# A change to a kernel

A Trainium2 kernel in raw Bass. Each change is traced through the code before it is run; then its result is given, and at the end why.

## The inputs

From the reference program:

~~~python
kernel_name = 'mk_cond_resid_d1_seqx_r2_324d77'
_drawn_inputs = setup_inputs
def setup_inputs(seed: int=0):
    np.random.seed(seed)
    _w = jnp.asarray
    def _rec_inputs():
        import jax
        import jax.numpy as jnp
        _rk = jax.random.key(seed)
        x = 7.22e-05 + 1 * jax.random.normal(jax.random.fold_in(_rk, 1), (16, 512, 1024), jnp.float32)
        _lenS = 512 - jax.random.randint(jax.random.fold_in(_rk, 7), (16,), 0, max(1, 512 // 4) + 1, jnp.int32)
        _lenS2 = 512 - jax.random.randint(jax.random.fold_in(_rk, 8), (16,), 0, max(1, 512 // 4) + 1, jnp.int32)
        cond_2048 = jax.random.bernoulli(jax.random.fold_in(_rk, 11), 0.5063, (16, 1024)).astype(jnp.float32)
        return (x, cond_2048)
    x, cond_2048 = _rec_inputs()
    def _L0_cond_setup():
        import jax, jax.numpy as jnp
        import numpy as np
        NH = 8
        NEG = -1e+30
        key = jax.random.key(seed)
        k1, k2, k3, k4 = jax.random.split(key, 4)
        B, D, T = (4, 512, 1024)
        x = jax.random.normal(k1, (B, D, T), dtype=jnp.float32)
        mask = jax.random.randint(k2, (B, T), 0, 2).astype(jnp.float32)
        lim = float(np.sqrt(6.0 / (D + D)))
        Wq = jax.random.uniform(k3, (D, D), dtype=jnp.float32, minval=-lim, maxval=lim)
        Wo = jax.random.uniform(k4, (D, D), dtype=jnp.float32, minval=-lim, maxval=lim)
        return {'x': x, 'mask': mask, 'Wq': Wq, 'Wo': Wo}
    _L0_cond_all = _L0_cond_setup()
    _L0_cond_in = {k: v for k, v in _L0_cond_all.items() if k in ('Wq', 'Wo')}
    del _L0_cond_all
    return {'x': x, 'cond_2048': cond_2048, 'L0_cond_Wq': _L0_cond_in['Wq'], 'L0_cond_Wo': _L0_cond_in['Wo']}
def setup_inputs(seed=0):
    import zlib
    import numpy as np
    out = dict(_drawn_inputs(seed))
    spreads = {}
    factors = {}
    for name, (base, spread) in spreads.items():
        noise = np.random.default_rng([zlib.crc32(name.encode()), seed]).standard_normal(out[name].shape)
        drawn = base * np.exp(spread * noise) if base else spread * noise
        out[name] = jnp.asarray(drawn.astype(out[name].dtype))
    for name, factor in factors.items():
        out[name] = (out[name] * factor).astype(out[name].dtype)
    return out
~~~

## The kernel

This version passes the check below. Parts that the changes do not touch are left out, as marked.

~~~python
from contextlib import ExitStack
import concourse.bass as bass
from concourse import mybir
P = 128
F32 = mybir.dt.float32
F32R = mybir.dt.float32r
BF16 = mybir.dt.bfloat16
F16 = mybir.dt.float16
I32 = mybir.dt.int32
ALU = mybir.AluOpType
ACT = mybir.ActivationFunctionType
AX = mybir.AxisListType
HEADS = 8
DK = 64
PAIRS = HEADS // 2
NEG = -1e30
SLOTS = 4
# ... lines 18 to 50 left out
STEPS_540 = [
    (0, ((0, 0, 270, 0), (1, 0, 242, 270))),
    (1, ((0, 270, 540, 0), (2, 0, 242, 270))),
    (None, ((4, 324, 540, 0),)),
    (2, ((1, 242, 540, 0), (3, 0, 176, 298))),
    (3, ((2, 242, 540, 0), (3, 176, 352, 298))),
# ... lines 57 to 84 stand in the diff
    (2, 0): [("gather", 0, 5), ("gather", 0, 6), ("scatter", -1, 0)], (2, 4): [("gather", 0, 7), ("gather", 0, 8)],
    (3, 0): [("gather", 0, 9), ("sum_tokens", 0, 5)], (3, 2): [("scatter", -1, 1)], (3, 4): [("scatter", -1, 2), ("sum_tokens", 0, 6)],
    (4, 0): [("sum_tokens", 0, 7), ("gather", 2, 0)], (4, 2): [("scatter", -1, 3)], (4, 4): [("sum_tokens", 0, 8), ("gather", 2, 1)],
# ... lines 88 to 90 left out
class Form:
    def __init__(self, name, NT, R, T, NP, NA, split, steps=()):
        self.name, self.NT, self.R, self.T = name, NT, R, T
# ... lines 94 to 103 left out
        self.in_place = bool(steps)
        self.SU = len(steps) if steps else 2 * NT
        pieces = [piece for _, group in steps for piece in group]
        self.spare_red = sum(len(steps[j][1]) for j in REDUCE_ORDER[:REDUCE_ORDER.index(SPARE) + 1]) if steps else 0
        self.max_ends = [max((i + 1 for i, piece in enumerate(piece for j in REDUCE_ORDER for piece in steps[j][1]) if piece[0] == k),
                             default=0) for k in range(NT)] if steps else []
        self.EU = len(pieces) if steps else 2 * NT
# ... lines 111 to 114 left out
    def rows(self, k):
        return self.RL if k == self.NTALL - 1 else self.R
def in_place_jobs(has_prev, has_next):
# ... lines 118 to 124 stand in the diff
            if has_prev or chunks is None or len(chunks) == 4:
                table[h, slot].append((0, name, arg, chunks))
# ... lines 127 to 138 stand in the diff
    return table
def misc_jobs(form, has_prev, has_next):
    NT = form.NT
    if form.in_place:
        return in_place_jobs(has_prev, has_next)
    table = {(h, k): [] for h in range(HEADS) for k in range(NT)}
    def whole(part, name, arg, at):
        table[at].append((part, name, arg, None))
    def in_chunks(name, arg, first, last):
        if first == last:
            table[first] += [(0, name, arg, (0, 1)), (1, name, arg, (2, 3))]
        else:
            table[first] += [(0, name, arg, (0,)), (1, name, arg, (1,))]
            table[last] += [(0, name, arg, (2,)), (1, name, arg, (3,))]
    if form.split:
        for h in range(HEADS):
            if h > 0 or has_prev:
                whole(1, "L", h - 1, (h, 2))
        for pair, places in V_STEPS.items():
            if pair < PAIRS or has_next:
                for i, (h, k, part) in enumerate(places):
                    whole(part, "V", (pair, i), (h, k))
        for first, last, name, arg in PAIR_STEPS:
            if (has_prev if name == "out" else name == "w" or arg[0] < PAIRS or has_next):
                in_chunks(name, arg, *(LAST_W_AT if name == "w" and not has_next else (first, last)))
# ... lines 164 to 173 left out
        for jobs in table.values():
# ... lines 175 to 195 left out
    for jobs in table.values():
        jobs.sort(key=lambda entry: entry[0])
    return table
def pool_jobs(form, has_prev, has_next, has_third):
    NT, NTAIL = form.NT, form.NTAIL
    table = {(h, k): [] for h in range(HEADS) for k in range(NT)}
    steps = list(table)
    if form.in_place:
        for at, jobs in IN_PLACE_POOL.items():
# ... lines 205 to 248 left out
def masked_at(form):
    return MASKED_AT if form.split else [(2, 4)]
def vector_jobs(form, has_prev, has_next):
    table = {(h, k, a): [] for h in range(HEADS) for k in range(form.NT) for a in range(2)}
    for h in range(HEADS):
        if h > 0 or has_prev:
            for quarter, at in enumerate(RECIPROCAL_AT if form.split else [(2, 1), (3, 0), (3, 1), (4, 0)]):
                table[(h, *at)].append(("reciprocal", quarter))
            for half, at in enumerate(SCALE_AT if form.split else [(4, 1), (4, 1)]):
                table[(h, *at)].append(("scale", half))
    if form.split:
        for at, pair in CTX_LOW_AT.items():
            if pair < PAIRS - 1 or has_prev:
                table[at].append(("ctx_low", pair))
        if not has_next:
            for k, at in enumerate(LAST_W_PART_AT):
                table[at].append(("w_part", k))
    return table
def front_jobs(form):
    if form.in_place:
        return ([("xT", k, -1) for k in range(form.NT)] + [("proj", (0, 0), 0), ("proj", (0, 1), 0)]
                + [("V", (0, 0), 0), ("V", (0, 1), 0), ("proj", (1, 0), 0), ("order", 1, 0), ("proj", (1, 1), 0)]
                + [("first", 0, 0)] + [("mT", (0, part), 0) for part in range(len(ROW_PARTS))])
    return ([("xT", k, -1) for k in range(form.NT)] + [("proj", (0, 0), 0), ("proj", (0, 1), 0)]
            + [("V", (0, 0), 0), ("V", (0, 1), 0), ("proj", (1, 0), 0)]
# ... lines 274 to 288 stand in the diff
        out = []
        for name, arg, back in jobs:
# ... lines 291 to 297 stand in the diff
    def give_table(table, ended):
        out, banks = {}, {}
        for step, jobs in table.items():
            out[step] = []
            for part, name, arg, chunks in jobs:
                before = None
                ends = chunks is None or chunks[-1] == 3
                if bankless(name):
# ... lines 306 to 312 stand in the diff
                    del banks[name, arg]
                out[step].append((part, name, arg, chunks, bank, before, ends))
        assert not banks
        return out, ended
    def one_later(ended):
        return [(bank, job and (job[0], job[1], job[2] - 1)) for bank, job in ended]
    front, ended = give_list(front_jobs(form), [(0, None), (1, None)])
    tables = []
    for b in range(batches):
        table, ended = give_table(misc_jobs(form, b > 0, b < batches - 1), ended if b == 0 else one_later(ended))
# ... lines 323 to 330 stand in the diff
def wait_alone(eng, sem, value, passed):
    if not isinstance(value, int) or value > 0:
        eng.wait_ge(sem, value)
        eng.sem_inc(passed, 1)
def attention_kernel(nc, x_rows, mask_t, wq, wqT, woT, out_rows, B, T, D):
    KD = D // P
# ... lines 337 to 339 left out
    SCALE = float(DK) ** -0.5
    with ExitStack() as ctx:
# ... lines 342 to 347 left out
        ST = [psum(f"scores{i}", [P, 512], F32) for i in range(3)]
        MX = [psum(f"max_scores{i}", [P, 512], F32) for i in range(2)]
# ... lines 350 to 365 left out
        wqT_loaded, loaded, mask_loaded, consts_made, iotas_made, consts_cast, mask_cast, counted, pos_step, pos_done, g_made, \
            g_kept, place_step, onehots_made, perm_made, idx_made, jidx_made, ops_cleared = sems.values()
# ... lines 368 to 371 left out
        exp_done, xT_kept, hi_done, v_kept = sem("exp_done"), sem("xT_kept"), sem("hi_done"), sem("v_kept")
# ... lines 373 to 377 left out
        ctx_done, xv_done, xsum_step, masks_made = sem("ctx_done"), sem("xv_done"), sem("xsum_step"), sem("masks_made")
# ... lines 379 to 499 left out
        def _(sp):
# ... lines 501 to 503 left out
            def body(f, t, plan):
                NT, R = f.NT, f.R
                def copy_operands(s, h):
                    slot, r0, stage = h % SLOTS, DK * (h % 2), (h // 2) % 2
# ... lines 508 to 536 left out
        def _(pool):
# ... lines 538 to 549 left out
            def body(f, t, plan):
# ... lines 551 to 580 left out
                def job(name, ahead, arg, b):
# ... lines 582 to 606 left out
                def add_tile(s, h, k):
# ... lines 608 to 614 left out
                    pool.wait_ge(exp_done, f.EU * s + f.tile_ends[k])
# ... lines 616 to 625 left out
                def batch(b, par, table, has_prev, has_next):
                    jobs = pool_jobs(f, has_prev, has_next, b + 2 < B)
# ... lines 628 to 653 left out
        def _(act):
            act.wait_ge(consts_made, 8)
            def body(f, t, plan):
# ... lines 657 to 681 left out
                def job(name, arg, bank, b, par):
# ... lines 683 to 711 left out
                    elif name == "V":
# ... lines 713 to 717 left out
                        nc.scalar.copy(t["V"][:R, g % 2, 4 * part:4 * part + n, :],
                                       MB[bank][:R, 0:n * P].rearrange("r (k c) -> r k c", k=n)).then_inc(v_kept, 1)
                def keep_sums(s, bank):
                    act.wait_ge(l_ready, s + 1)
                    at_least(act, ctx_done, s)
                    if f.in_place:
                        nc.scalar.activation(t["rsum"][:], MB[bank][:, 0:H], ACT.Ln, bias=tiny[:, 0:1]).then_inc(logs_done, 1)
                        act.wait_ge(logs_done, s + 1)
                        nc.scalar.activation(t["rsum"][:], t["rsum"][:], ACT.Exp, scale=-1.0).then_inc(rsum_done, 1)
                        return
                    nc.scalar.activation(t["rsum"][:], MB[bank][:, 0:H], ACT.Identity,
                                         bias=tiny[:, 0:1]).then_inc(rsum_done, 1)
                def row_part(h, part, s, bank):
                    act.wait_ge(mT_ready, 2 * s + part + 1)
                    at_least(act, s_ready, f.SU * (s - SLOTS + 1))
                    first, past = ROW_PARTS[part]
                    nc.scalar.copy(t["ops"][DK:DK + 1, h % SLOTS, OPX, R * first:R * past],
                                   MB[bank][0:1, 0:R * (past - first)]).then_inc(mrow_done, 1)
# ... lines 736 to 744 left out
                def ctx_high(b, pair):
                    act.wait_ge(ctx_done, HEADS * b + 2 * pair + 2)
# ... lines 747 to 765 left out
                for name, arg, bank, before in plan[0]:
# ... lines 767 to 770 left out
                    elif name not in ("order", "first"):
                        job(name, arg, bank, 0 if name in ("proj", "V") else -1, 1)
                    if f.split and (name, arg) == ("xT", NT - 1):
                        keep_G(1, MX[1])
                    if f.in_place and (name, arg) == ("V", (0, 0)):
                        keep_G(2, ST[1])
                    if f.in_place and (name, arg) == ("proj", (1, 0)):
                        keep_G(3, ST[2])
                if f.split and not f.in_place:
# ... lines 780 to 783 left out
                def exponentials(s, h, b, j, scores):
                    pieces = f.steps[j][1]
                    act.wait_ge(s_ready, f.SU * s + SCORE_ORDER.index(j) + 1)
                    for i, (k, q0, q1, c0) in enumerate(pieces):
# ... lines 788 to 791 left out
                        nc.scalar.activation(t["Pt"][:R, n % f.NP, q0:q1],
                                             scores[:R, c0:c0 + q1 - q0], ACT.Exp,
                                             bias=t["kbias"][:R, b, k:k + 1], scale=SCALE).then_inc(exp_done, 1)
                def batch_in_place(b, par, table, has_prev, has_next):
                    def finish(h, slot):
# ... lines 797 to 822 stand in the diff
                                elif has_prev:
# ... lines 824 to 832 stand in the diff
                        return
                    for h in range(HEADS):
                        s = HEADS * b + h
                        for k in range(NT):
# ... lines 837 to 844 left out
                            for half in range(2):
                                act.wait_ge(s_ready, 2 * n + half + 1)
                                nc.scalar.activation(t["Pt"][:R, (NT * s + k) % f.NP, half * H:half * H + H],
                                                     ST[(2 * (NT * h + k) + half) % 3][:R, 0:H], ACT.Exp,
                                                     bias=t["kbias"][:R, b, k:k + 1],
                                                     scale=SCALE).then_inc(exp_done, 1)
                            for part, name, arg, chunks, bank, before, ends in table[h, k]:
                                if not ends:
                                    continue
                                if name == "L":
                                    keep_sums(s - 1, bank)
                                elif name == "mT":
                                    max_row(arg, b, s + 1, bank)
                                elif name != "order":
                                    job(name, arg, bank, b, par)
                            if f.split and not has_prev and (h, k) in WO_HIGH_AT:
                                wo_high(WO_HIGH_AT.index((h, k)))
                            if f.split and (h, k) in CTX_HIGH_AT:
                                pair = CTX_HIGH_AT[h, k]
                                if pair < PAIRS - 1:
# ... lines 865 to 867 left out
                            if has_next and (h, k) in masked_at(f):
                                zero_masked(b + 1, masked_at(f).index((h, k)))
# ... lines 870 to 877 stand in the diff
            fitting_form(act, body)
        @block.vector
        def _(dve):
# ... lines 881 to 903 left out
            def body(f, t, plan):
# ... lines 905 to 986 left out
                def column_part(s, h, part):
                    first, past = ROW_PARTS[part]
                    dve.wait_ge(mx_red, f.EU * s + max(f.max_ends[first:past]))
# ... lines 990 to 994 left out
                def job(name, arg, bank, b, par, s):
# ... lines 996 to 1000 left out
                        nc.vector.tensor_tensor(t["L"][:, g % 2, cols], MB[bank][:, 0:H],
                                                t["H"][:, g % 2, cols].bitcast(F32), ALU.subtract).then_inc(lo_done, 1)
# ... lines 1003 to 1012 left out
                def reciprocal(s, quarter):
                    dve.wait_ge(rsum_done, s + 1)
                    cols = slice(H * quarter // 4, H * (quarter + 1) // 4)
                    nc.vector.reciprocal(t["rsum"][:, cols], t["rsum"][:, cols]).then_inc(recip_step, 1)
                def correct(s, bank):
                    dve.wait_ge(rsum_done, s + 1)
                    nc.vector.tensor_tensor(t["rtmp"][:], t["rsum"][:], MB[bank][:, 0:H], ALU.mult).then_inc(recip_step, 1)
                def normalize(s):
                    dve.wait_ge(recip_step, 2 * s + 1)
                    nc.vector.scalar_tensor_tensor(out=t["rsum"][:], in0=t["rtmp"][:], scalar=-2.0, in1=t["rsum"][:], op0=ALU.add,
                                                   op1=ALU.mult).then_inc(recip_step, 1)
                def ctx_low(b, pair):
                    dve.wait_ge(ctx_hi_done, PAIRS * b + pair + 1)
                    nc.vector.tensor_tensor(t["ctxT_lo"][:, pair, :], t["ctx"][:, pair % 2, :],
                                            t["ctxT"][:, pair, :].bitcast(F32), ALU.subtract).then_inc(ctx_lo_done, 1)
                def scale(s, h, b, par, half):
                    if half == 0:
                        dve.wait_ge(recip_step, (2 if f.in_place else 4) * (s + 1))
# ... lines 1031 to 1041 left out
                    if f.in_place:
# ... lines 1043 to 1045 left out
                        if half == 1:
                            last.then_inc(ctx_done, 1)
# ... lines 1048 to 1051 left out
                    if half == 1:
                        last.then_inc(ctx_done, 1)
                def alone(name, arg, b, par, h):
                    if name == "reciprocal":
                        reciprocal(HEADS * b + h, arg)
                    elif name == "scale":
                        if h < 0:
                            scale(HEADS * b + h, HEADS + h, b - 1, 1 - par, arg)
                        else:
                            scale(HEADS * b + h, h, b, par, arg)
                    elif name == "ctx_low":
                        ctx_low(b - 1 if arg == PAIRS - 1 else b, arg)
                    elif name == "w_part":
                        add_w_part(b, arg)
# ... lines 1066 to 1100 left out
                if f.in_place:
                    nc.vector.memset(t["mxp"][:, :, NT - 1, 2:3], -3e38).then_inc(pad_set, 1)
# ... lines 1103 to 1116 stand in the diff
                    if f.split and (name, arg) == ("xT", NT - 1):
                        move_tables()
                    if f.split and (name, arg) == ("proj", (0, 0)):
                        hot_tiles(t["late_hot_tile"])
                    if f.split and (name, arg) == ("proj", (0, 1)):
                        hot_row_of(1)
                if not f.in_place:
                    for m in range(2 * NT):
                        reduce_max(1, 1, m)
                def batch_in_place(b, par, table, has_prev, has_next):
                    def finish(h, slot, names):
# ... lines 1128 to 1134 stand in the diff
                        for j, step in enumerate(REDUCE_ORDER):
                            slot = SCORE_ORDER.index(step) + 1
                            if step != SPARE:
# ... lines 1138 to 1170 stand in the diff
                        return
                    extras = vector_jobs(f, has_prev, has_next)
                    late = []
                    for h in range(HEADS):
                        s = HEADS * b + h
                        for k in range(NT):
                            for a in range(2):
                                if h < HEADS - 2 or has_next:
                                    reduce_max(s + 2, h + 2, 2 * k + a)
                                done = [j for j in table[h, k] if j[1] in ("proj", "out", "xT", "order") and j[6]]
                                due = [j for j in done if j[0] == 0] if a == 1 else late
                                for part, name, arg, chunks, bank, before, ends in due:
                                    job(name, arg, bank, b, par, s - 1)
                                if a == 1:
                                    late = [j for j in done if j[0] == 1]
                                for name, arg in extras[h, k, a]:
                                    alone(name, arg, b, par, h - 1)
                                if f.split and not has_prev and a == 0 and (h, k) in HOT_ROW_AT:
                                    hot_row_of(2 + HOT_ROW_AT.index((h, k)))
                    assert not late
                def tail(jobs):
# ... lines 1192 to 1199 stand in the diff
                                alone("ctx_low", PAIRS - 1, B, B % 2, -1)
                    if f.split:
                        for k, bank in enumerate(MX + ST):
                            finish_last(k, bank)
                run_batches(dve, f, plan, batch, tail)
            fitting_form(dve, body)
        @block.tensor
        def _(pe):
# ... lines 1208 to 1216 left out
            def body(f, t, plan):
                NT, R, C, H, NTALL = f.NT, f.R, f.C, f.H, f.NTALL
                def order(b, bank, col):
# ... lines 1220 to 1263 left out
                def scores(s, s2, h, k):
# ... lines 1265 to 1268 left out
                    banks, count = [], 2 * NT * HEADS
# ... lines 1270 to 1279 left out
                def first_product(s, s4, h, j):
# ... lines 1281 to 1284 left out
                    at_least(pe, exp_done, f.EU * (s - 1) + f.step_ends[j])
# ... lines 1286 to 1300 left out
                def spare_piece(h, mb, both):
# ... lines 1302 to 1304 left out
                                            start=True, stop=not both)
                    if both:
# ... lines 1307 to 1317 stand in the diff
                                                    t["Pt"][:R, (NT * s + k) % f.NP, half_cols(half)],
                                                    start=(k == 0), stop=(k == NT - 1))
                        last.then_inc(pv_done, 1)
                def times_values(s, p, h, k):
                    if k == 0:
                        at_least(pe, ctx_done if f.split else ct_kept, s)
                        at_least(pe, v_kept, 2 * p + 2)
                        if f.split:
                            at_least(pe, mrow_done, min(s + 3, HEADS * B))
                    for half in range(2):
                        pe.wait_ge(exp_done, 2 * (NT * s + k) + half + 1)
                        last = nc.tensor.matmul(CT[DK * half:DK * half + DK, 0:H],
                                                t["V"][:R, (h // 2) % 2, k, DK * (h % 2):DK * (h % 2) + DK],
# ... lines 1331 to 1333 left out
                def bank_left(name, arg, b):
                    if name == "xT":
                        at_least(pe, xlo_done if f.split else xT_kept, NT * (b + 1) + arg + 1)
                    elif name == "xbar":
# ... lines 1338 to 1340 left out
                    elif name == "first":
# ... lines 1342 to 1370 left out
                def job(name, arg, bank, before, b, par, s, chunks=range(KD)):
# ... lines 1372 to 1398 left out
                    elif name == "proj":
                        g, half = arg
                        if chunks[0] == 0:
                            pe.wait_ge(xlo_done if f.split else xT_kept, NT * (b + g // PAIRS + 1))
# ... lines 1403 to 1407 left out
                    elif name == "V":
                        g, part = arg
                        pe.wait_ge(q_kept if f.keeps_q else lo_done, 2 * (PAIRS * b + g) + 2)
# ... lines 1411 to 1418 left out
                            last = nc.tensor.matmul(mb[:R, P * i:P * i + P], t["L"][:, g % 2, cols], identR[:],
                                                    start=False, stop=True)
                        last.then_inc(v_ready, 1)
                    elif name == "mT" and f.in_place:
                        first, past = ROW_PARTS[arg[1]]
# ... lines 1424 to 1428 left out
                    elif name == "mT":
                        pe.wait_ge(mcol_done, s + 1)
                        if f.split:
                            at_least(pe, ctx_done, s - 2)
# ... lines 1433 to 1435 left out
                    elif name == "L":
# ... lines 1437 to 1441 left out
                    elif name == "out":
                        if chunks[0] == 0:
                            pe.wait_ge(ctx_lo_done if f.split else ctx_done, (PAIRS if f.split else HEADS) * b)
# ... lines 1445 to 1452 left out
                for (name, arg, bank, before), (_, _, b) in zip(plan[0], front_jobs(f)):
                    if before:
                        bank_left(*before)
# ... lines 1456 to 1462 stand in the diff
                            pe.wait_ge(g_kept, 2)
                        for m in range(2 * NT):
# ... lines 1465 to 1471 stand in the diff
                        make_G(1, MX[1], (arg,))
                    if f.in_place and name in ("proj", "V") and arg[0] == 0:
                        make_G(2 + (name == "V"), ST[1 + (name == "V")], (2 * arg[1], 2 * arg[1] + 1))
                if not f.in_place:
# ... lines 1476 to 1483 left out
                def misc(jobs, b, par, s, part):
                    for at, name, arg, chunks, bank, before, ends in jobs:
                        if at == part and not (name == "L" and f.split):
                            job(name, arg, bank, before, b, par, s + 1 if name == "mT" else s - 1, chunks or range(KD))
                def batch_in_place(b, par, table, has_prev, has_next):
                    def run(h, slot):
                        for part, name, arg, chunks, bank, before, ends in table[h, slot]:
                            job(name, arg, bank, before, b, par, HEADS * b + (arg if name == "L" else arg[0] if name == "mT" else h),
                                chunks or range(KD))
                    for h in range(HEADS):
# ... lines 1494 to 1497 left out
                                first_product(s + 1, 2 * b + (h + 1) // SLOTS, h + 1, j)
                        for j in SCORE_ORDER[:5]:
# ... lines 1500 to 1510 stand in the diff
                        return
                    for h in range(HEADS):
                        s = HEADS * b + h
                        for k in range(NT):
# ... lines 1515 to 1521 left out
                            for at, name, arg, chunks, bank, before, ends in table[h, k]:
                                if name == "L" and f.split:
                                    job(name, arg, bank, before, b, par, s - 1)
                            for back, tile in f.values_at.get(k, ()):
                                if h >= back:
                                    times_values(s - back, PAIRS * b + (h - back) // 2, h - back, tile)
                                elif has_prev:
                                    times_values(s - 1, PAIRS * b - 1, HEADS - 1, tile)
                            misc(table[h, k], b, par, s, 1)
                def out_of_pairs(k, bank, pairs):
                    if pairs[0] == 0:
                        pe.wait_ge(ctx_lo_done, PAIRS * B - 1)
                        if bank in MX and not f.in_place:
                            pe.wait_ge(mx_red, 2 * NT * HEADS * B)
                        else:
                            pe.wait_ge(exp_done, f.EU * HEADS * B)
                    else:
                        pe.wait_ge(ctx_lo_done, PAIRS * B)
# ... lines 1540 to 1544 left out
                def tail(jobs):
                    def last_values():
                        for tiles in f.values_at.values():
                            for back, tile in tiles:
                                if back:
                                    times_values(HEADS * B - 1, PAIRS * B - 1, HEADS - 1, tile)
                    if not f.split:
                        last_values()
                        for name, arg, bank, before in jobs:
                            job(name, arg, bank, before, B, B % 2, HEADS * B - 1)
                        return
                    banks = MX + ST
# ... lines 1557 to 1563 stand in the diff
                    for k in range(NT):
                        if k > 2:
                            out_of_pairs(k, banks[k], range(3))
                        out_of_pairs(k, banks[k], range(3, 4))
                run_batches(pe, f, plan, batch, tail)
# ... lines 1569 to 1574 left out
    B, D, T = x.shape
# ... lines 1576 to 1590 left out
~~~

## The check

Each version is built for the chip and then run in the instruction-level simulator with its race detector on. The run must end, and the outputs must be finite and agree with the reference within bounds. A version can fail by a data race, a semaphore race, a deadlock, NaN or inf, wrong values, a read of memory that it has not written, or a refusal by the build. The simulator fills memory that was never written with NaN and refuses most reads of bytes that still belong to an earlier tile.

## Change 1, to the kernel above

~~~diff
--- before.py
+++ after.py
@@ -57,28 +57,29 @@
     (4, ((3, 352, 540, 324), (4, 0, 324, 0)))]
 SPARE = 2
 EXP_AND_LN = 6
-REDUCE_ORDER = (0, 1, 3, 2, 4, 5)
+REDUCE_ORDER = (0, 1, 2, 3, 4, 5)
 SCORE_ORDER = (0, 1, 3, 4, 5, 2)
 ROW_PARTS = ((0, 3), (3, 5))
 COLUMN_AFTER = {4: 0, 5: 1}
 IN_PLACE_JOBS = {
-    0: [(1, "proj", (1, 1), (0, 1)), (2, "proj", (1, 1), (2, 3)), (3, "proj", (2, 0), (0, 1)), (4, "proj", (2, 0), (2, 3)),
-        (5, "proj", (2, 1), (0, 1)), (6, "proj", (2, 1), (2, 3))],
-    1: [(1, "out", 0, (0,)), (2, "out", 0, (1,)), (3, "out", 0, (2,)), (4, "out", 0, (3,)), (5, "V", (1, 0), None),
-        (5, "proj", (3, 0), (0, 1)), (6, "V", (1, 1), None), (6, "proj", (3, 0), (2, 3))],
-    2: [(1, "out", 1, (0,)), (2, "out", 1, (1,)), (3, "out", 1, (2,)), (4, "out", 1, (3,)), (5, "out", 2, (0, 1)),
-        (6, "out", 2, (2, 3))],
-    3: [(1, "out", 3, (0,)), (2, "out", 3, (1,)), (3, "out", 3, (2,)), (4, "out", 3, (3,)), (5, "V", (2, 0), None),
-        (5, "proj", (3, 1), (0, 1)), (6, "V", (2, 1), None), (6, "proj", (3, 1), (2, 3))],
-    4: [(1, "out", 4, (0,)), (2, "out", 4, (1,)), (3, "out", 4, (2,)), (4, "out", 4, (3,)), (5, "xT", 0, None), (6, "xT", 1, None)],
-    5: [(1, "xT", 2, None), (2, "xT", 3, None), (3, "xT", 4, None), (4, "V", (3, 0), None), (5, "proj", (4, 0), (0, 1)),
-        (6, "V", (3, 1), None), (6, "proj", (4, 0), (2, 3))],
-    6: [(1, "proj", (4, 1), (0, 1)), (2, "proj", (4, 1), (2, 3)), (3, "proj", (5, 0), (0, 1)), (4, "proj", (5, 0), (2, 3)),
-        (5, "xbar", 0, None), (5, "V", (4, 0), None), (6, "V", (4, 1), None)],
-    7: [(1, "w", 0, (0,)), (2, "w", 0, (1,)), (3, "w", 0, (2,)), (4, "w", 0, (3,))]}
+    0: [(2, "V", (0, 0), None), (4, "V", (0, 1), None), (4, "proj", (1, 1), (0,)), (5, "proj", (1, 1), (1, 2)),
+        (6, "proj", (1, 1), (3,)), (6, "proj", (2, 0), (0,)), (7, "proj", (2, 0), (1, 2)), (8, "proj", (2, 0), (3,))],
+    1: [(2, "V", (1, 0), None), (4, "V", (1, 1), None), (4, "proj", (2, 1), (0,)), (5, "proj", (2, 1), (1, 2)),
+        (6, "proj", (2, 1), (3,)), (6, "out", 0, (0,)), (7, "out", 0, (1, 2)), (8, "out", 0, (3,))],
+    2: [(2, "out", 1, (0,)), (4, "out", 1, (1,)), (5, "out", 1, (2,)), (6, "out", 1, (3,)), (6, "out", 2, (0,)),
+        (7, "out", 2, (1, 2)), (8, "out", 2, (3,))],
+    3: [(2, "V", (2, 0), None), (4, "V", (2, 1), None), (4, "proj", (3, 0), (0,)), (5, "proj", (3, 0), (1, 2)),
+        (6, "proj", (3, 0), (3,)), (6, "out", 3, (0,)), (7, "out", 3, (1, 2)), (8, "out", 3, (3,))],
+    4: [(2, "proj", (3, 1), (0, 1)), (4, "proj", (3, 1), (2,)), (5, "proj", (3, 1), (3,)), (5, "out", 4, (0,)),
+        (6, "out", 4, (1,)), (7, "out", 4, (2,)), (8, "out", 4, (3,))],
+    5: [(2, "xT", 0, None), (4, "xT", 1, None), (5, "xT", 2, None), (6, "V", (3, 0), None), (6, "xT", 3, None),
+        (7, "V", (3, 1), None), (7, "xT", 4, None), (8, "xbar", 0, None)],
+    6: [(2, "proj", (4, 0), (0, 1)), (4, "proj", (4, 0), (2, 3)), (5, "proj", (4, 1), (0, 1)), (6, "proj", (4, 1), (2, 3)),
+        (7, "proj", (5, 0), (0, 1)), (8, "proj", (5, 0), (2, 3))],
+    7: [(2, "w", 0, (0,)), (4, "w", 0, (1,)), (5, "w", 0, (2,)), (6, "w", 0, (3,))]}
 IN_PLACE_ORDER_AT = [(1, 2), (1, 3), (1, 4), (1, 5), (1, 6), (2, 2), (2, 3), (2, 4), (2, 5), (3, 2), (3, 3), (3, 4), (3, 6), (4, 2)]
 IN_PLACE_HOT_ROW_AT = [(0, 0), (0, 2), (1, 2), (1, 3), (1, 4), (1, 5), (2, 0), (2, 2), (2, 3), (2, 4), (2, 5), (3, 2), (3, 3), (3, 4)]
-IN_PLACE_CTX_HIGH_AT = {0: 3, 4: 0, 5: 1, 6: 2}
+IN_PLACE_CTX_HIGH_AT = {1: 3, 5: 0, 6: 1, 7: 2}
 IN_PLACE_POOL = {
     (0, 0): [("add_w", -1, 0), ("add_w", -1, 1)], (0, 2): [("scatter", -1, 5)], (0, 4): [("add_w", -1, 2), ("scatter", -1, 6)],
     (1, 0): [("add_w", -1, 3), ("scatter", -1, 7)], (1, 2): [("add_w", -1, 4)], (1, 4): [("scatter", -1, 8), ("scatter", -1, 9)],
@@ -118,7 +119,7 @@
     table = {(h, slot): [] for h in range(HEADS) for slot in range(1, 9)}
     for h, jobs in IN_PLACE_JOBS.items():
         for slot, name, arg, chunks in jobs:
-            if name == "out" and not has_prev or name == "xT" and not has_next or arg == (1, 1) and not has_prev and name == "proj":
+            if name == "out" and not has_prev or name == "xT" and not has_next or not has_prev and (name, arg) in (("proj", (1, 1)), ("V", (0, 0)), ("V", (0, 1))):
                 continue
             if name in ("proj", "V") and arg[0] >= PAIRS and not has_next:
                 continue
@@ -127,12 +128,13 @@
             elif chunks[-1] == 3:
                 table[h, slot].append((0, name, arg, None))
         if h < HEADS - 1 or has_next:
-            table[h, 4].insert(0, (0, "first", h + 1, None))
+            table[h, 3].insert(0, (0, "first", h + 1, None))
         table[h, 2].insert(0, (0, "second", h, None))
         if h < HEADS - 1 or has_next:
-            table[h, 7].append((0, "mT", (h + 1, 0), None))
-            table[h, 8].append((0, "mT", (h + 1, 1), None))
-        table[h, 8].append((0, "L", h, None))
+            table[h, 7].insert(0, (0, "mT", (h + 1, 0), None))
+            table[h, 8].insert(0, (0, "mT", (h + 1, 1), None))
+        if h > 0 or has_prev:
+            table[h, 4].insert(0, (0, "L", h - 1, None))
     if not has_prev:
         for i, at in enumerate(IN_PLACE_ORDER_AT):
             table[at].append((0, "order", 2 + i, None))
@@ -274,15 +276,15 @@
             + ([("order", 1, 0)] if form.split else []) + [("proj", (1, 1), 0)]
             + [("proj", (2, 0), 0), ("mT", 0, 0)])
 def tail_jobs(form):
-    if form.in_place:
-        return []
     return [("L", -1, 0)] + ([] if form.split else [("out", k, 0) for k in range(form.NT)])
 def with_banks(form, batches):
     def bankless(name):
         return form.split and not form.in_place and name == "mT"
-    def give(name, arg, back, ended, busy):
-        bank = next(k for k, job in ended if k not in busy)
-        return bank, dict(ended)[bank]
+    def give(ended, busy, soon):
+        order = [k for k, job in ended if k not in busy]
+        jobs = dict(ended)
+        bank = order[-1] if soon and jobs[order[0]] and jobs[order[0]][0] == "L" else order[0]
+        return bank, jobs[bank]
     def end(bank, job, ended):
         return [entry for entry in ended if entry[0] != bank] + [(bank, job)]
     def give_list(jobs, ended):
@@ -291,7 +293,7 @@
             if bankless(name):
                 out.append((name, arg, None, None))
                 continue
-            bank, before = give(name, arg, back, ended, ())
+            bank, before = give(ended, (), False)
             ended = end(bank, (name, arg, back), ended)
             out.append((name, arg, bank, before))
         return out, ended
@@ -306,7 +308,7 @@
                     out[step].append((part, name, arg, chunks, None, None, True))
                     continue
                 if chunks is None or chunks[0] == 0:
-                    banks[name, arg], before = give(name, arg, 0, ended, banks.values())
+                    banks[name, arg], before = give(ended, banks.values(), form.in_place and step[1] == 4)
                 bank = banks[name, arg]
                 if ends:
                     ended = end(bank, (name, arg, 0), ended)
@@ -323,8 +325,6 @@
         tables.append(table)
     tail, _ = give_list(tail_jobs(form), one_later(ended))
     return front, tables, tail
-def sums_bank_of(table, h=HEADS - 1):
-    return next(entry[4] for entry in table[h, 8] if entry[1] == "L")
 def at_least(eng, sem, value):
     if not isinstance(value, int) or value > 0:
         eng.wait_ge(sem, value)
@@ -797,26 +797,25 @@
                         for part, name, arg, chunks, bank, before, ends in table[h, slot]:
                             if not ends:
                                 continue
-                            if name == "mT":
+                            if name == "L":
+                                keep_sums(HEADS * b + arg, bank)
+                            elif name == "mT":
                                 row_part(arg[0], arg[1], HEADS * b + arg[0], bank)
-                            elif name not in ("L", "order", "first", "second"):
+                            elif name not in ("order", "first", "second"):
                                 job(name, arg, bank, b, par)
-                    sums_bank = sums_bank_of(plan[1][b - 1])
                     for h in range(HEADS):
                         s = HEADS * b + h
                         for j in range(len(f.steps)):
                             if j == SPARE:
                                 bank = next(entry[4] for entry in table[h, 2] if entry[1] == "second")
                             exponentials(s, h, b, j, MB[bank] if j == SPARE else S[f.steps[j][0]])
-                            if j == 0 and (h > 0 or has_prev):
-                                keep_sums(s - 1, sums_bank)
                             if j != SPARE:
                                 finish(h, SCORE_ORDER.index(j) + 1)
                             if j == 3 and has_next and 2 <= h < 2 + f.NA:
                                 zero_masked(b + 1, h - 2)
                             if not has_prev and h in (0, 1) and j in (1, 4):
                                 wo_high(2 * h + (j == 4))
-                            if j == 4 and h in IN_PLACE_CTX_HIGH_AT:
+                            if j == 1 and h in IN_PLACE_CTX_HIGH_AT:
                                 pair = IN_PLACE_CTX_HIGH_AT[h]
                                 if pair < PAIRS - 1:
                                     ctx_high(b, pair)
@@ -824,9 +823,6 @@
                                     ctx_high(b - 1, pair)
                         for slot in (6, 7, 8):
                             finish(h, slot)
-                        sums_bank = sums_bank_of(table, h)
-                    if not has_next:
-                        keep_sums(HEADS * B - 1, sums_bank)
                 def batch(b, par, table, has_prev, has_next):
                     if f.in_place:
                         batch_in_place(b, par, table, has_prev, has_next)
@@ -870,8 +866,7 @@
                 def tail(jobs):
                     if not f.split:
                         keep_ctx(HEADS * B - 1, HEADS - 1)
-                    if not f.in_place:
-                        keep_sums(HEADS * B - 1, jobs[0][2])
+                    keep_sums(HEADS * B - 1, jobs[0][2])
                     if f.split:
                         ctx_high(B - 1, PAIRS - 1)
                 run_batches(act, f, plan, batch, tail)
@@ -1103,14 +1098,14 @@
                 for name, arg, bank, before in plan[0]:
                     if name == "mT" and f.in_place:
                         if arg[1] == 0:
-                            for j in REDUCE_ORDER[4:]:
+                            for j in REDUCE_ORDER[3:]:
                                 reduce_step(0, 0, j, S[f.steps[j][0]])
                         column_part(0, 0, arg[1])
                     elif name == "mT":
                         for m in range(2 * NT):
                             reduce_max(0, 0, m)
                     elif name == "first":
-                        for j in REDUCE_ORDER[:3]:
+                        for j in REDUCE_ORDER[:2]:
                             reduce_step(0, 0, j, S[f.steps[j][0]])
                         reduce_step(0, 0, SPARE, MB[bank])
                     job(name, arg, bank, -1 if name == "xT" else 0, 1 if name == "xT" else 0, 0)
@@ -1128,7 +1123,6 @@
                         for part, name, arg, chunks, bank, before, ends in table[h, slot]:
                             if ends and name in names:
                                 job(name, arg, bank, b, par, 0)
-                    sums_bank = sums_bank_of(plan[1][b - 1])
                     for h in range(HEADS):
                         s = HEADS * b + h
                         ahead = h < HEADS - 1 or has_next
@@ -1138,33 +1132,29 @@
                                 finish(h, slot, ("out",))
                             if ahead:
                                 if step == SPARE:
-                                    bank = next(entry[4] for entry in table[h, 4] if entry[1] == "first")
+                                    bank = next(entry[4] for entry in table[h, 3] if entry[1] == "first")
                                 reduce_step(s + 1, h + 1, step, MB[bank] if step == SPARE else S[f.steps[step][0]])
                                 if step in COLUMN_AFTER:
                                     column_part(s + 1, h + 1, COLUMN_AFTER[step])
                             if step != SPARE:
                                 finish(h, slot, ("proj", "xT", "order"))
-                            if j == 0 and (h > 0 or has_prev):
-                                correct(s - 1, sums_bank)
+                            if j == 4 and (h > 0 or has_prev):
+                                correct(s - 1, next(entry[4] for entry in table[h, 4] if entry[1] == "L"))
+                            if j == 5 and (h > 0 or has_prev):
                                 normalize(s - 1)
                                 for half in range(2):
                                     alone("scale", half, b, par, h - 1)
                             if not has_prev and (h, j) in IN_PLACE_HOT_ROW_AT:
                                 hot_row_of(2 + IN_PLACE_HOT_ROW_AT.index((h, j)))
-                            if h in IN_PLACE_CTX_HIGH_AT and j == 5:
+                            if h in IN_PLACE_CTX_HIGH_AT and j == 2:
                                 pair = IN_PLACE_CTX_HIGH_AT[h]
                                 if pair < PAIRS - 1 or has_prev:
                                     alone("ctx_low", pair, b, par, h)
-                        finish(h, 6, ("proj", "out", "xT", "order"))
-                        sums_bank = sums_bank_of(table, h)
+                        for slot in (6, 7, 8):
+                            finish(h, slot, ("proj", "out", "xT", "order"))
                     if not has_next:
                         for k in range(NT):
                             alone("w_part", k, b, par, 0)
-                        correct(HEADS * B - 1, sums_bank)
-                        normalize(HEADS * B - 1)
-                        for half in range(2):
-                            alone("scale", half, B, B % 2, -1)
-                        alone("ctx_low", PAIRS - 1, B, B % 2, -1)
                 def batch(b, par, table, has_prev, has_next):
                     if f.in_place:
                         batch_in_place(b, par, table, has_prev, has_next)
@@ -1192,8 +1182,12 @@
                     for name, arg, bank, before in jobs:
                         job(name, arg, bank, B, B % 2, HEADS * B - 1)
                         if name == "L":
-                            for quarter in range(4):
-                                alone("reciprocal", quarter, B, B % 2, -1)
+                            if f.in_place:
+                                correct(HEADS * B - 1, bank)
+                                normalize(HEADS * B - 1)
+                            else:
+                                for quarter in range(4):
+                                    alone("reciprocal", quarter, B, B % 2, -1)
                             for half in range(2):
                                 alone("scale", half, B, B % 2, -1)
                             if f.split:
@@ -1307,11 +1301,13 @@
                         last = nc.tensor.matmul(mb[:R, c0:c0 + q1 - q0], ops[:, OPY, tile_cols(k)], ops[:, OPX, q0:q1],
                                                 start=False, stop=True)
                     last.then_inc(s_ready if both else mx_ready, 1)
-                def all_values(s, p, h):
-                    pe.wait_ge(v_kept, 2 * p + 2)
-                    at_least(pe, ctx_done, s)
-                    pe.wait_ge(exp_done, f.EU * (s + 1))
-                    for k in range(NT):
+                def values(s, tiles):
+                    h, p = s % HEADS, s // 2
+                    for k in tiles:
+                        if k == 0:
+                            pe.wait_ge(v_kept, 2 * p + 2)
+                            at_least(pe, ctx_done, s)
+                            pe.wait_ge(exp_done, f.EU * (s + 1))
                         for half in range(2):
                             last = nc.tensor.matmul(CT[DK * half:DK * half + DK, 0:H],
                                                     t["V"][:R, (h // 2) % 2, k, DK * (h % 2):DK * (h % 2) + DK],
@@ -1456,7 +1452,7 @@
                     if f.split and (name, arg) == ("proj", (0, 0)):
                         pe.wait_ge(wlo_done, 1)
                     if name == "mT" and f.in_place and arg[1] == 0:
-                        for j in REDUCE_ORDER[4:]:
+                        for j in REDUCE_ORDER[3:]:
                             first_product(0, 0, 0, j)
                     elif name == "mT" and not f.in_place:
                         if f.split:
@@ -1465,7 +1461,7 @@
                             max_scores(0, 0, 0, m)
                     if name == "first":
                         pe.wait_ge(g_kept, KD)
-                        for j in REDUCE_ORDER[:3]:
+                        for j in REDUCE_ORDER[:2]:
                             first_product(0, 0, 0, j)
                     job(name, arg, bank, None, b, b % 2, 0)
                     if f.split and name == "xT" and arg < KD:
@@ -1500,11 +1496,11 @@
                             second_product(s, h, j)
                         for slot, j in enumerate(SCORE_ORDER[:5], 1):
                             run(h, slot)
+                            if (h > 0 or has_prev) and slot <= 3:
+                                values(s - 1, ((0, 1), (2,), (3, 4))[slot - 1])
                             next_head(j)
-                        run(h, 6)
-                        run(h, 7)
-                        all_values(s, PAIRS * b + h // 2, h)
-                        run(h, 8)
+                        for slot in (6, 7, 8):
+                            run(h, slot)
                 def batch(b, par, table, has_prev, has_next):
                     if f.in_place:
                         batch_in_place(b, par, table, has_prev, has_next)
@@ -1557,7 +1553,9 @@
                     out_of_pairs(0, banks[0], range(3))
                     for name, arg, bank, before in jobs:
                         job(name, arg, bank, before, B, B % 2, HEADS * B - 1)
-                    if not f.in_place:
+                    if f.in_place:
+                        values(HEADS * B - 1, range(NT))
+                    else:
                         last_values()
                     for k in (1, 2):
                         out_of_pairs(k, banks[k], range(3))
~~~

### Trace

1. The diff, hunk by hunk.
 - Tables: `REDUCE_ORDER` puts SPARE third. `IN_PLACE_JOBS` moves V, proj, out, xT, xbar and w. `IN_PLACE_CTX_HIGH_AT` moves one head later.
 - `in_place_jobs`: front V jobs are skipped in batch 0, "first" goes to slot 3, mT leads slots 7 and 8, and L becomes `h - 1` in slot 4.
 - `tail_jobs`, `give`: a tail L exists, and in slot 4 a bank last used by L may be avoided. `sums_bank_of` goes.
 - ACT: `keep_sums` moves into `finish`, and `ctx_high` to j == 1.
 - DVE: front ranges change, `correct` is at j 4, normalize and scale at j 5, `ctx_low` at j 2, slots 6 to 8 are finished, and the tail does the last head.
 - PE: `values(s, tiles)` runs the previous head in slots 1 to 3; front ranges and tail change.

2. Do score production and reduction keep one order? PE issues first products by `SCORE_ORDER[:5]` = 0, 1, 3, 4, 5. The "first" job runs at the start of slot 3, after `next_head(1)` and before `next_head(3)`, giving 0, 1, 2, 3, 4, 5, which is the new `REDUCE_ORDER`. The front issues `[:2]`, then SPARE, then `[3:]` on both PE and DVE. `spare_red` becomes 2+2+1 = 5 and `max_ends` is computed from the same constant. For `column_part` 0 after step 4, tiles 0 to 2 end with step 3, so no later reduction is needed. DVE looks up "first" in `table[h, 3]`, where it now stands.

3. Are the V counts right with g = 0 in its own batch? The front keeps 2 (V pair 0), and batch 0 adds pairs 1, 2, 3, making 8. Batch 1 at h = 0 adds pair 0, making 10. `values` waits `2 * p + 2` with p = s // 2: s = 0 needs 2, s = 7 needs 8, s = 8 needs 10 and runs at batch 1, h = 1. The last head needs 8B, and 2 + 6 + 8(B-1) = 8B. The V matmul waits `2 * (PAIRS * b + g) + 2`: for g = 0, b = 1 that is 10, two from each of five projections, which proj (4,0) and (4,1) at h = 6 supply.

4. Can a V slot or a `q` slot be overwritten early? V uses `g % 2`. Pair 2 replaces pair 0 at h = 3 slot 2; head 1's values ran at h = 2. Pair 3 replaces pair 1 at h = 5 slot 6; head 3 ran at h = 4. The next pair 0 replaces pair 2 at h = 0, and head 5 ran at h = 6. The next pair 1 replaces pair 3 at h = 1 slot 2, and head 7 ran at h = 0 slots 1 to 3. For `q`, proj (2,0) ends at h = 0 slot 8 after V 0 at slots 2 and 4; proj (3,0) ends at h = 3 after V 1; proj (4,0) at h = 6 after V 2; proj (5,0) after V 3 at h = 5. ACT's wait before its V copy is among the left-out lines; the required older heads are always issued earlier.

5. Two rotating MB banks: can a job wait for L while DVE needs that job before `correct`? DVE finishes slot 4 at j 4 before `correct`. Batch 0, h = 1: slot 2 gives second A, V B, order A; slot 3 gives first B, order A. In slot 4 L takes B. V (1,1) sees [A order, B L] and takes A. The appended order sees [B L, A V]; `order[-1] if soon` picks A. So the slot-4 order does not wait for L. In slot 5 the next order takes B after L, and DVE reaches it at j 5, after `correct`. At h = 5, xT 0 sits in slot 2, L takes its bank in slot 4, xT 1 takes the one of first, and xT 2 in slot 5 takes L's bank: again after `correct`.

6. Does that slot-5 job also need `normalize`, which DVE does after the finish at j 5? `normalize` reads `rtmp` and `rsum`, not MB, and `correct` is the last MB reader with its own increment. The threshold in `bank_left` for L is left out; a threshold of `2 * s + 1` suffices, one of `2 * s + 2` would hang. This stays open, without a printed line against it.

7. With a bank held open: batch 1, h = 2. second takes X, out 1 opens Y, first takes X, L takes X, out 1 ends in slot 6, out 2 takes X after L, mT takes Y in slots 7 and 8. DVE's new `for slot in (6, 7, 8)` evacuates out 1 and out 2; ACT does the same slots for mT. mT in slot 7 waits for out 1's evacuation, which follows j 5 on DVE. No loop back to PE appears, since the j 5 reductions were produced in slot 5.

8. Are probabilities overwritten before the delayed `values`? `Pt` uses `n % f.NP`, and `pv_done` is incremented for every tile, as before (the increment stands inside `for k`). "first" in slot 3 reuses "second"'s bank, so it waits for ACT's SPARE exponential, which writes tile 4. Were NP 5 or 6, that exponential would need tile 4 or 3 of the previous head, issued only after "first", a cycle. With NP of 7 or more no such wait arises. NP and lines 788 to 791 are left out, so no fault can be asserted.

9. CT and scaling. `values` at k = 0 waits `ctx_done` ≥ s, met by DVE at j 5 of the preceding head. The scale of s-1 follows slots 1 to 3 of head s. `start=(k == 0)` and `stop` still cover one group per half; the halves start at partitions 0 and 64, so separate quadrants. Interposed matmuls go to other banks. Where two groups shared a bank and quadrant the Trainium skill's PSUM page warns that `first_mm` clears bits; that does not arise between these halves.

10. ctx has two slots. Pair 0 is copied high at h = 5 j 1 and low at DVE j 2; head 4's scale into that slot is at h = 5 j 5. Pair 1 goes at h = 6, head 6 scales at h = 7. Pair 2 goes at h = 7, next head 0 scales at h = 1. Pair 3 goes at h = 1 j 1 after head 7's scale at h = 0 j 5. `ctx_low` waits `ctx_hi_done`, so ACT's read is ordered before the scale. out 0 at h = 1 slot 6 needs pair 3 low, done at j 2. ctxT pair 0 is rewritten at h = 5, after out 4 at h = 4 slot 8; ACT's lines ordering this are partly left out.

11. xT overwrite: proj (3,1) ends at h = 4 slot 5, and xT starts at h = 5, each engine having finished that projection first. xbar at h = 5 slot 8 depends on Pool steps left out; printed sums reach index 8 at (4, 4).

12. Tail: PE does out pairs 0 to 2 (needs `PAIRS * B - 1`, met at h = 7 j 2), L, then `values`. ACT does `keep_sums(…, jobs[0][2])` and `ctx_high`; DVE does `correct`, `normalize`, two scales, `ctx_low`. Thus `rsum_done` and `recip_step` reach s + 1 and 2(s + 1) once. The removed in-loop calls have exactly these replacements.

13. Weighing: the counts, banks and buffer lifetimes that are printed agree. The riskiest access is the delayed read of `Pt` in `values`, along with the reuse of L's bank in slot 5. The bank case is closed on the printed side by `if j == 4 … correct`; the `Pt` case rests on an unseen NP. The forecast is a pass, with a deadlock the likeliest failure.

Verdict before the run: it passes the check (chance of passing: 69 in 100).

### Result

The version passed the check.

## Why change 1 passed

A near version deadlocked:

~~~text
DeadlockException: Deadlock detected!
simulate(): machine quiescent with 8 timeline(s) still parked — deadlock:
  Core 0: PE waits for DVE, DVE waits for PE.
  The program has branches, so an instruction said to be still to come may never run.
  Core 0: PE is stuck at I-60117 (EventSemaphore, just before kernel.py:1364): lo_done (Sem143) is 15 and must be >= 16. DVE I-41425 (TensorTensor, kernel.py:996) would add 1, but comes 4 instructions after I-41418, where DVE is stuck; 368 more instructions would add to it.
[cut]
~~~

From that version to this one:

~~~diff
--- before.py
+++ after.py
@@ -309,5 +309,5 @@
                     continue
                 if chunks is None or chunks[0] == 0:
-                    banks[name, arg], before = give(ended, banks.values(), form.in_place and step[1] in (4, 5))
+                    banks[name, arg], before = give(ended, banks.values(), form.in_place and step[1] == 4)
                 bank = banks[name, arg]
                 if ends:
~~~

The place most easily broken is the bank chosen for "out" 4 at h = 4 of batch 1. "second" takes X, proj (3,1) opens Y, "first" and then L take X. In slot 5 proj (3,1) ends, so the order is [X: L, Y: proj], and `out` opens in that slot.

With `step[1] in (4, 5)`, `give` sees L first and returns `order[-1]`, the bank of proj (3,1). PE then needs lo_done ≥ 2·(4+3)+2 = 16 inside `run(h, 5)`. DVE adds that in the slot-5 `finish`, after `reduce_step` of step 5. Its scores come from `next_head(j)`, which PE issues only after `run(h, slot)`. That is the printed 15 against 16 at `I-60117`. The wait that holds DVE at `I-41418` is not named; step 5's reduction is likely.

With `step[1] == 4`, `out` 4 takes L's bank, which `correct` frees at j 4. Of the next head's scores that needs none later than step 4's, already issued after slot 4. In slot 4 itself L's bank must be avoided, since `correct` follows step 4's reduction. The rule comes from the code: a bank taken in slot n must be freed by work that needs no score issued after `run(h, n)`.

On a chip. No chip run of this version is shown, and a pass in the simulator leaves that open.

The trace in hindsight. The forecast was right. Step 5 decided it: it showed the slot-4 choice avoiding L and slot-5 reuse of L's bank following `correct`. It never tried a projection ending in slot 5, the near version's case.

Step 2 is false in "tiles 0 to 2 end with step 3": tile 2's last piece, (2, 242, 540, 0), is in step 4, so its `max_ends` is 8; `column_part` after step 4 still holds. Step 8's "reuses "second"'s bank" is not general: in step 5's own h = 1 example "second" has A and "first" B.

The run settles as harmless the doubts on L's threshold in step 6 and NP in step 8. Steps 4, 6, 8, 10 and 11 rested partly on left-out lines.

To carry over. When a change alters which rotating PSUM bank a job takes, find for each slot the instruction that frees that bank and check that it needs nothing the matmul queue issues only after that job. Try the slot where one job ends and another opens.
